# A change to a kernel

A Trainium2 kernel in raw Bass. Each change is traced through the code before it is run; then its result is given, and at the end why.

## The inputs

The reference program's inputs, by name, type and shape:

~~~text
x: float32 [3327, 128]
adj: float32 [3327, 3327]
L0_gnn_W: float32 [128, 128]
L0_gnn_b: float32 [128]
L1_gnn_cmt_weight: float32 [4096, 1]
L1_gnn_W: float32 [128, 128]
L1_gnn_a1: float32 [128, 1]
L1_gnn_a2: float32 [128, 1]
L2_gnn_node_weight: float32 [256, 128]
L2_gnn_node_bias: float32 [128]
L2_gnn_edge_weight: float32 [128, 128]
L2_gnn_edge_bias: float32 [128]
L3_gnn_gat_W: float32 [3, 128, 128]
L3_gnn_gat_a: float32 [3, 256, 1]
L3_gnn_edge_Wih: float32 [384, 128]
L3_gnn_edge_Whh: float32 [384, 128]
L3_gnn_edge_bih: float32 [384]
L3_gnn_edge_bhh: float32 [384]
L3_gnn_node_Wih: float32 [384, 128]
L3_gnn_node_Whh: float32 [384, 128]
L3_gnn_node_bih: float32 [384]
L3_gnn_node_bhh: float32 [384]
~~~

## The kernel

This version passes the check below. Parts that the changes do not touch are left out, as marked.

~~~python
from contextlib import ExitStack
import concourse.bass as bass
from concourse import mybir
from concourse.alu_op_type import AluOpType as ALU
ACT = mybir.ActivationFunctionType
AX = mybir.AxisListType
F32, BF16, F16, F8, I8, I32 = (mybir.dt.float32, mybir.dt.bfloat16, mybir.dt.float16, mybir.dt.float8e4,
                               mybir.dt.int8, mybir.dt.int32)
N, F = 3327, 128
P = 128
TILES = -(-N // P)
NP = TILES * P
GROUPS = TILES // 2
GW = 2 * P
CHUNKS = GROUPS
CW = 2 * GW
TURNED = 6
PLAIN = TILES - TURNED
SC = TURNED * P
# ... lines 20 to 25 stand in the diff
ALPHA = 0.2
EPS = 1e-5
FAR = -1e30
MAX_WIDTH = 512
BLOCKS = [(o, min(MAX_WIDTH, NP - o)) for o in range(0, NP, MAX_WIDTH)]
NB = len(BLOCKS)
BT = MAX_WIDTH // P
G3 = 3 * F
VR = 6 * HEADS
WIN = 128.0
WINDOWS = 14
# ... lines 37 to 39 left out
def program(nc, d, out):
    ctx = ExitStack()
    with ctx:
        def sb(name, shape, dt=F32):
            return ctx.enter_context(nc.sbuf_tensor(name, shape, dt))
        def sem(name):
            return ctx.enter_context(nc.semaphore(name))
        x = sb("x", [P, TILES, F])
        y = sb("y", [P, TILES, F])
        xT = sb("xT", [P, NP])
        es = sb("es", [P, TILES, F])
        es_flat = es[:].rearrange("p t f -> p (t f)")
        shared = sb("shared", [P, NP])
# ... lines 53 to 55 left out
        def piece(space, at, width):
            return space[:, at:at + width]
        pos8 = arena[:].bitcast(F8).rearrange("p (t n) -> p t n", t=TILES)
        E = [piece(arena, k * NP, NP) for k in range(3)]
        rows = [piece(arena, 3 * NP, NP), piece(ring_flat, 0, NP), piece(ring_flat, NP, NP)]
        half_ = lambda space, k: space[:, k * NP // 2:(k + 1) * NP // 2].bitcast(BF16)
# ... lines 62 to 68 stand in the diff
        EL = [es_flat, turned_tile[1], turned_tile[0], shared[:]]
        rp = xT
        mbc_general = [piece(arena, k * NP, NP) for k in (3, 4)]
        turned_general = piece(arena, 5 * NP, NP)
        x16 = shared[:].bitcast(F16).rearrange("p (t k f) -> p t k f", t=TILES, k=2)
# ... lines 74 to 80 left out
        spare = sb("spare", [P, MC + MC // 2])
        trash = piece(spare, MC, MC // 2).bitcast(BF16)
# ... lines 83 to 94 left out
        hb = sb("hb", [P, 2, F])
        ident = sb("ident", [P, P])
        nid = sb("nid", [P, P])
        ones = sb("ones", [P, P])
# ... lines 99 to 103 left out
        W0 = sb("W0", [P, F])
        W1 = sb("W1", [P, F])
        ub_flat = ub[:].rearrange("p a n -> p (a n)")
        W1T = piece(ub_flat, 0, F)
        gWT = piece(ub_flat, F, HEADS * F).rearrange("p (k f) -> p k f", k=HEADS)
# ... lines 109 to 117 stand in the diff
        gW = sb("gW", [P, HEADS, F])
        epsc = sb("epsc", [P, 1])
        padded = hb[:, 1, 0:64]
# ... lines 121 to 130 left out
        rs, sd, D, dg, mn, fin, less_gap, rz = (cols[:, k, :] for k in range(8))
# ... lines 132 to 139 left out
        row = sb("row", [1, 4])
        flag = sb("flag", [1, 4], I32)
# ... lines 142 to 155 left out
        ps = ctx.enter_context(nc.psum_tensor("ps", [P, 8, MAX_WIDTH], F32))
# ... lines 157 to 167 left out
        weights_in = sem("weights_in")
        x_in = sem("x_in")
        side_product = sem("side_product")
        yw_done = sem("yw_done")
        dot_done = sem("dot_done")
        gl_pre = sem("gl_pre")
# ... lines 174 to 181 stand in the diff
        tile_used = sem("tile_used")
        kept_used = sem("kept_used")
        quarter_out = sem("quarter_out")
        row_total = sem("row_total")
        last_block = sem("last_block")
        summed = sem("summed")
        checked = sem("checked")
        diag_done = sem("diag_done")
        small = sem("small")
        flag_ready = sem("flag_ready")
# ... lines 192 to 194 left out
        sd_done = sem("sd_done")
        D_done = sem("D_done")
        xs_done = sem("xs_done")
# ... lines 198 to 200 left out
        z_out = sem("z_out")
# ... lines 202 to 309 left out
        late_spaces = [one_space, LateCell(shared[:, NP // 2:NP // 2 + 8 * F], one_space),
                       LateCell(es_flat[:, 16 * F:24 * F], one_space)]
# ... lines 312 to 322 stand in the diff
        aside_strips = {0: piece(gru_flat, 0, SC), 22: piece(gru_flat, SC, SC), 1: piece(gb_flat, 0, SC), 2: piece(y_flat, MC, SC)}
        def strip(t):
            if t in aside_strips:
                return aside_strips[t]
            return piece(spare, (t - 23) * SC, SC) if t > 22 else piece(arena, (t - 1) * PITCH, SC)
# ... lines 328 to 332 left out
            return 16 * SLOT[:s + 1].count(SLOT[s])
        def nat_width(t):
# ... lines 335 to 348 stand in the diff
        R3 = R2 + NB * TILES
        RELU_TILES = list(range(2, TILES, 3))
        RP_ACT, FIRST = 5, 4
        PARTS = [(0, FIRST * MAX_WIDTH), (FIRST * MAX_WIDTH, NP)]
# ... lines 353 to 384 left out
        def ge(eng, s, value):
            if not isinstance(value, int) or value > 0:
                eng.wait_ge(s, value)
# ... lines 388 to 398 left out
        def chunks():
            for b, (o_, w) in enumerate(BLOCKS):
                for t in range(TILES):
# ... lines 402 to 408 stand in the diff
            for e in range(2):
# ... lines 410 to 438 stand in the diff
                    sp.wait_ge(checked, tile_checked(before))
                    sp.wait_ge(pos_done, patterned(before))
# ... lines 441 to 464 stand in the diff
            def layer2(general):
                if general:
                    for t in range(TILES):
# ... lines 468 to 472 left out
                        sp.dma_start(EL[0], d["adj"][t // 2, :, t % 2]).then_inc(gl_in, 16)
# ... lines 474 to 546 left out
        def _(pool):
            g_ = nc.gpsimd
            g_.memset(ones[:], 1.0).then_inc(consts, 1)
# ... lines 550 to 554 left out
            g_.memset(gs[:], 0.0).then_inc(consts, 1)
            g_.affine_select(out=lone[:], in_=ones[:, 0:1], compare_op=ALU.is_ge, fill=0.0, base=1 - P,
                             pattern=[[0, 1]], channel_multiplier=1).then_inc(consts, 1)
            for c in range(WINDOWS):
                g_.memset(wcount[:, c:c + 1], float(WINDOWS - c)).then_inc(consts, 1)
                g_.memset(wdown[:, c:c + 1], float(c)).then_inc(consts, 1)
            pool.wait_ge(consts, 5 + 2 * WINDOWS)
# ... lines 562 to 567 stand in the diff
                pool.wait_ge(y_done, g + 1)
                g_.tensor_tensor(yw[:, 2 * g:2 * g + 2], y[:, 2 * g:2 * g + 2], w2_row[:, None, :].to_broadcast([P, 2, F]),
                                 ALU.mult).then_inc(yw_done, 1)
            def layer2(general):
# ... lines 572 to 574 left out
                g_.tensor_copy(aside[:, :, None], x[:, :, F - 1:F]).then_inc(aside_done, 1)
                pool.wait_ge(aside_done, 1)
                g_.memset(x[:, :, F - 1:F], 1.0).then_inc(aside_done, 1)
                def add_pairs(lo, hi):
                    for k in range(lo, hi):
                        pool.wait_ge(z_out, 2 + GROUPS + k + 1)
                        g_.tensor_tensor(y[:, 2 * k:2 * k + 2], hb4[:, 2 * (k % 2):2 * (k % 2) + 2], x[:, 2 * k:2 * k + 2],
                                         ALU.add).then_inc(y_done, 1)
                for n, (lo, hi) in enumerate(((0, BY_TILE), (BY_TILE, TILES))):
# ... lines 584 to 587 left out
                    g_.tensor_copy(x[:, lo:hi, F - 1:F], aside[:, lo:hi, None]).then_inc(aside_done, 1)
# ... lines 589 to 621 left out
            for g in range(GROUPS):
                w = three_spaces[g % 3]
                pool.wait_ge(n_done, GROUPS + g + 1)
                g_.tensor_tensor(w.hm, x[:, 2 * g:2 * g + 2], w.n, ALU.subtract).then_inc(hm_done, 1)
        @block.scalar
        def _(act):
            A_ = nc.scalar.activation
            def copy_u(g):
                act.wait_ge(last_block, g // 2 + 1)
                ge(act, z_done, 2 + g - 1)
                A_(ub[:, g % 2, 0:GW], ps_flat[:, g * GW:(g + 1) * GW], ACT.Copy).then_inc(u_out, 1)
# ... lines 633 to 637 left out
            def roots(n, lo, hi):
                act.wait_ge(mv_done, n + 1)
                A_(std[:, lo:hi], var[:, lo:hi], ACT.Sqrt, bias=epsc[:], scale=1 / F).then_inc(root, 1)
            def turn_copy(n, b, bank, sums=None):
                o_, w = BLOCKS[b]
                act.wait_ge(turned, n + 1)
                if sums is None:
                    A_(xT[:, o_:o_ + w], ps[:, bank, 0:w], ACT.Copy).then_inc(xT_done, 1)
                    return
                real = min(w, N - o_)
                op = A_(xT[:, o_:o_ + real], ps[:, bank, 0:real], ACT.Copy, accum_out=sums[:, b:b + 1])
# ... lines 649 to 703 stand in the diff
                    dot(g - 3)
            roots(0, 0, TILES)
            for g in range(GROUPS - 3, GROUPS):
                dot(g)
            A_(zf[:, 0:1], ones[:, 0:1], ACT.Exp)
            def row_scores(b):
                o_, w = BLOCKS[b]
                act.wait_ge(f1_done, b + 1)
                A_(rp[:, o_:o_ + w], ps[:, b, 0:w], ACT.Relu, bias=spans[:, 0:1]).then_inc(rp_done, 1)
            for b in range(NB):
                turn_copy(b, b, TURN1[b], xs7)
                if b == 2:
                    act.wait_ge(small, GAP_READY)
# ... lines 717 to 722 left out
            def layer2(general):
                if general:
                    for b, (o_, w) in enumerate(BLOCKS):
                        act.wait_ge(gl_mm, b + 1)
                        A_(shared[:, o_:o_ + w], ps[:, b, 0:w], ACT.Copy).then_inc(gl_bc, 1)
# ... lines 728 to 889 left out
            def node():
# ... lines 891 to 897 left out
                for g in range(GROUPS):
                    act.wait_ge(u7_done, g + 1)
                    ge(act, g3_done, GROUPS + g - 1)
                    A_(ub[:, g % 2, 0:GW], NU(g % 2), ACT.Copy, scale=1.0 / HEADS).then_inc(u7_out, 1)
# ... lines 902 to 909 left out
                act.wait_ge(small, OUT_READY)
                for t in range(OUT_VE, TILES):
                    A_(x[:, t], y[:, t], ACT.Identity, scale=rstd[:, t:t + 1], bias=diff[:, t:t + 1]).then_inc(x_rest, 1)
# ... lines 913 to 917 left out
        def _(pe):
            mm = nc.tensor.matmul
# ... lines 920 to 932 stand in the diff
                    last = mm(Z(par)[:, tt], lhsT=ub[:, par, tt * P:(tt + 1) * P], rhs=w, start=True, stop=True)
                last.then_inc(z_done, 1)
            def turn(first, before, banks):
                for b, (o_, w) in enumerate(BLOCKS):
                    pe.wait_ge(x_done, first + (o_ + w) // P)
                    if b >= len(banks):
                        pe.wait_ge(xT_done, before + b + 1 - len(banks))
# ... lines 940 to 968 stand in the diff
                at = t % BT * P
                def itself():
                    mm(ps[:, b, at:at + P], lhsT=scaled[:, s % 8], rhs=ident[:], start=False, stop=False)
                if not start and t // BT == b:
                    itself()
                moving = strip(t)[:, o_ - MC:o_ - MC + w] if o_ >= MC else tile_space[SLOT[s]][:, o_:o_ + w]
                op = mm(ps[:, b, 0:w], lhsT=scaled[:, s % 8], rhs=moving, start=start, stop=stop)
# ... lines 976 to 995 stand in the diff
                    if b == 0:
                        pe.wait_ge(tile_in[SLOT[s]], tile_count(s))
# ... lines 998 to 1008 stand in the diff
                for s in range(LAST_STEPS, TILES):
                    if b == 0:
                        pe.wait_ge(xs_done, s + 1)
                        pe.wait_ge(tile_in[SLOT[s]], tile_count(s))
# ... lines 1013 to 1023 stand in the diff
            product(0, GROUPS - 1, (GROUPS - 1) % 2, W0[:], Z0)
            def keep_busy(bank, rhs, times):
# ... lines 1026 to 1031 stand in the diff
                mm(ps[:, b, 0:w], lhsT=w12[:, 0:1].to_broadcast([P, P]), rhs=xT[:, o_:o_ + w], start=True, stop=True).then_inc(f1_done, 1)
            for b, (o_, w) in enumerate(BLOCKS):
# ... lines 1034 to 1036 left out
                for q in range(w // P):
                    last = nc.tensor.transpose(ps[:, TURN1[b], q * P:(q + 1) * P], x[:, o_ // P + q], ident[:])
                last.then_inc(turned, 1)
                if b == 1:
                    pe.wait_ge(small, FM_READY)
                    nc.tensor.transpose(ps[0:2, 7, P:2 * P], fm, ident[:]).then_inc(side_product, 1)
                if b == 2:
                    pe.wait_ge(small, FR_READY)
                    mm(ps[:, 7, 2 * P:2 * P + 2], lhsT=ones[0:2, :], rhs=fr[:, 2:4], start=True, stop=True).then_inc(side_product, 1)
# ... lines 1046 to 1048 left out
            def layer2(general):
                if general:
                    pe.wait_ge(gl_pre, 1)
                    mm(ps[:, 7, 0:P], lhsT=ones[:], rhs=hb[:, 0], start=True, stop=True).then_inc(gl_row, 1)
# ... lines 1053 to 1112 left out
            def after_layer2(negative):
                def layer3(negative):
                    def product3(b):
# ... lines 1116 to 1123 left out
                        for tt, t in enumerate(tiles_of(b)):
                            for k, (u, w) in enumerate(parts):
                                last = mm(ps[:, 6 + b % 2, tt * P:(tt + 1) * P], lhsT=u[:, b % 2, tt * P:(tt + 1) * P],
# ... lines 1127 to 1157 left out
                def gate_products(k, u, cut, xcut):
                    ge(pe, g_out, k - 1)
                    par = k % 2
                    for tt in range(2):
# ... lines 1162 to 1166 left out
                        last = mm(gt[:, F:G3], lhsT=ut, rhs=gru[:, 0, 0:2 * F], start=False, stop=True)
# ... lines 1168 to 1247 left out
                def turn_sums(b):
                    pe.wait_ge(sw_out, b + 1)
                    ge(pe, win_done, b - 1)
                    for tt, t in enumerate(tiles_of(b)):
                        last = nc.tensor.transpose(ps[:, 2 + b % 2, tt * P:(tt + 1) * P], binned[:, b % 2, tt * P:(tt + 1) * P], ident[:])
# ... lines 1253 to 1275 left out
                def heads(general):
                    if general:
# ... lines 1278 to 1280 left out
                        for k in range(HEADS):
# ... lines 1282 to 1289 left out
                            with pe.Fori(0, GROUPS) as g:
                                for tt in range(2):
                                    i = k * TILES + g * 2 + tt
                                    pe.wait_ge(fb_ve, i * 18 + 11)
                                    for b in range(NB):
                                        for q, t in enumerate(tiles_of(b)):
                                            last = nc.tensor.transpose(ps[:, b, q * P:(q + 1) * P], E[1][:, t * P:(t + 1) * P], ident[:])
                                        last.then_inc(fb_pe, 1)
                                    pe.wait_ge(fb_ve, i * 18 + 18)
                                    for t in range(TILES):
                                        last = mm(ps[:, 7, 0:P], lhsT=x[:, t], rhs=turned_general[:, t * P:(t + 1) * P], start=(t == 0),
# ... lines 1301 to 1305 left out
                    def head_product(k, b, bank):
# ... lines 1307 to 1309 left out
                        for tt, t in enumerate(tiles_of(b)):
                            last = mm(ps[:, bank, tt * P:(tt + 1) * P], lhsT=UT[:, t * P:(t + 1) * P], rhs=gW[:, k], start=True,
                                      stop=True)
                        last.then_inc(zh_done, 1)
                    for k in range(HEADS):
                        for t in range(TILES):
                            n = k * TILES + t
                            pe.wait_ge(q_ready, n + 1)
                            for b, (o_, w) in enumerate(BLOCKS):
# ... lines 1319 to 1327 left out
                                last = mm(ps[:, b, 0:w], lhsT=x[:, t], rhs=E[n % 3][:, o_:o_ + w], start=(t == 0), stop=(t == TILES - 1))
# ... lines 1329 to 1333 left out
                def node():
                    def node_gates(g):
# ... lines 1336 to 1342 left out
                        for tt in range(2):
# ... lines 1344 to 1347 left out
                            last = mm(gt[:, F:4 * F], lhsT=ut, rhs=gru[:, 2], start=False, stop=True)
                        last.then_inc(g3_done, 1)
                    for g in range(GROUPS):
# ... lines 1351 to 1353 left out
                        for tt in range(2):
                            last = nc.tensor.transpose(NU(g % 2)[:, tt * P:(tt + 1) * P], es[:, g * 2 + tt], ident[:])
# ... lines 1356 to 1375 left out
        def _(ve):
            v = nc.vector
            steps = [0]
            def step(ins):
                ins.then_inc(small, 1)
                steps[0] += 1
                ve.wait_ge(small, steps[0])
            ve.sem_inc(z_out, 2)
# ... lines 1384 to 1390 stand in the diff
                check(steps[0], DIAG_READY)
                step(v.tensor_tensor(W1x[:, 0:F], W1[:], ps[:, 7, P:2 * P], ALU.subtract))
                step(v.tensor_copy(W1x[:, F:F + 1], lone[:]))
                step(v.tensor_reduce(selE[:], selE4[:].rearrange("p a q -> p q a"), AX.X, ALU.add))
            def late_steps():
                ve.wait_ge(side_product, LATE_PRODUCTS)
# ... lines 1397 to 1410 left out
            def w2_steps():
                ve.wait_ge(side_product, W2_SPREAD)
                step(v.tensor_copy(w2_row, ps[:, 7, 3 * P:4 * P]))
                check(steps[0], W2_READY)
                step(v.tensor_reduce(w2_sum, w2_row, AX.X, ALU.add))
                step(v.tensor_scalar(w2_sum, w2_sum, -1.0, None, ALU.mult))
# ... lines 1417 to 1422 left out
            def scale(n):
                t = TILES - 1 - n
                if n == 0:
                    ve.wait_ge(x_in, 16)
                if n == STRIP_TILES:
                    ve.wait_ge(x_in, 32)
                if n == 8:
                    ve.wait_ge(kept_used, STRIP_TILES - 1)
                ge(ve, tile_used, n - 7)
                ve.wait_ge(sd_done, n + 1)
                v.reciprocal(D[:, t:t + 1], sd[:, t:t + 1]).then_inc(D_done, 1)
                ve.wait_ge(D_done, n + 1)
# ... lines 1435 to 1450 stand in the diff
                v.tensor_scalar(pos8[:, t, 0:MC], tile_space[SLOT[s]], 0.0, None, ALU.is_gt, saturate=False).then_inc(pos_done, 1)
# ... lines 1452 to 1458 stand in the diff
                v.tensor_scalar(pos8[:, t, MC:], strip(t), 0.0, None, ALU.is_gt, saturate=False).then_inc(pos_done, 1)
            def add_column(s):
                t = TILES - 1 - s
                if t < 3:
                    ve.sem_inc(added, 1)
# ... lines 1464 to 1466 left out
                ge(ve, added, s)
                if s == 0:
# ... lines 1469 to 1479 stand in the diff
                    for n in range(STRIP_TILES - 1) if s == STRIP_TILES - 1 else ():
                        strip_pattern(n)
# ... lines 1482 to 1510 stand in the diff
                    op = v.bn_stats(stats[:, 2 * g + tt], y[:, 2 * g + tt])
                op.then_inc(st_done, 1)
# ... lines 1513 to 1532 left out
            def split_x(c):
                cut = slice(2 * c, 2 * c + 2)
                ve.wait_ge(x_done, TILES + 2 * c + 2)
                v.tensor_copy(x16[:, cut, 0], x[:, cut]).then_inc(x16_done, 1)
# ... lines 1537 to 1542 stand in the diff
                if t == 3:
                    step(v.tensor_tensor(f2, f2, rstd, ALU.mult))
                if t == 4:
                    v.tensor_reduce(fm[:, 0:1], f2, AX.X, ALU.max)
# ... lines 1547 to 1550 left out
                if t == 9:
                    ve.wait_ge(side_product, SPAN_TURNED)
# ... lines 1553 to 1556 left out
                if t == 15:
                    ve.wait_ge(side_product, SPAN_SPREAD)
                    step(v.tensor_copy(spans, ps[:, 7, 2 * P:2 * P + 2]))
                if t == 16:
                    step(v.tensor_tensor(row[0:1, 2:3], spans[0:1, 0:1], spans[0:1, 1:2], ALU.add))
                    v.tensor_scalar(flag[0:1, 1:2], row[0:1, 2:3], SPAN, None, ALU.is_le)
                    v.scalar_tensor_tensor(flag[0:1, BOTH:BOTH + 1], row[0:1, 2:3], SPAN, flag[0:1, 0:1], ALU.is_le,
                                           ALU.min).then_inc(flag_ready, 1)
# ... lines 1565 to 1570 left out
            def finish0(g):
# ... lines 1572 to 1574 left out
                op.then_inc(z_out, 1)
                if g:
                    statistics0(g - 1)
# ... lines 1578 to 1583 stand in the diff
            variances(GROUPS, 0, TILES)
            inverse_roots(0, 0, TILES)
# ... lines 1586 to 2057 left out
DIAG_READY = 3
W1_READY = 4
W2_READY = 7
MIN_READY = 11
# ... lines 2062 to 2079 left out
def kernel(**inputs):
# ... lines 2081 to 2086 left out
    adj = np.pad(get("adj"), ((0, pad), (0, pad)))
    adjT = adj.T
    wide = np.pad(adjT, ((0, 0), (0, NB * MAX_WIDTH - NP)))
    xin = np.pad(get("x"), ((0, pad), (0, 0)))
    heads = get("L3_gnn_gat_W")
    arrays = {
# ... lines 2093 to 2099 stand in the diff
        "W1": get("L1_gnn_W"),
        "W1T": get("L1_gnn_W").T,
        "a12": np.concatenate([get("L1_gnn_a1"), get("L1_gnn_a2")], axis=1),
# ... lines 2103 to 2119 left out
~~~

## The check

Each version is built for the chip and then run in the instruction-level simulator with its race detector on. The run must end, and the outputs must be finite and agree with the reference within bounds. A version can fail by a data race, a semaphore race, a deadlock, NaN or inf, wrong values, a read of memory that it has not written, or a refusal by the build. The simulator fills memory that was never written with NaN and refuses most reads of bytes that still belong to an earlier tile. The race detector takes semaphore waits and drains, with what follows from them, as order. Queue order serves between TensorE's matmuls and transposes, except in the row-tile case below; on another engine it does not order a compute instruction's write after an earlier compute instruction's read, whatever the distance. It also counts as data races, when nothing orders them, two engines on one PSUM bank and 32-partition quadrant, reads included; two matmuls from different row tiles of one tiling mode into one bank and quadrant; and two Pool instructions in which different Q7 cores both read or both write the same 16 partitions, the cores being counted from each operand's start partition. A wait on an engine's compute instruction covers its earlier compute instructions. Most reads of SBUF or PSUM bytes last written under another tensor's name are refused, padding included.

## Change 1, to the kernel above

~~~diff
--- before.py
+++ after.py
@@ -20,6 +20,7 @@
 MC = NP - SC
 PITCH = NP // 4
 STRIP_TILES = TURNED
+PAIRS = STRIP_TILES // 2
 TAIL = 3
 LAST_STEPS = TILES - TAIL
 HEADS = 3
@@ -62,7 +63,8 @@
         tops = [half_(shared, 0), half_(arena, 8), half_(arena, 9)]
         below = [half_(arena, 10 + k) for k in range(3)]
         UT = shared
-        nat = [shared[:], xT[:]]
+        wide = [shared[:], xT[:]]
+        narrow = [piece(space, k * NP // 2, NP // 2) for space in (xT, shared) for k in range(2)]
         y_flat = y[:].rearrange("p t f -> p (t f)")
         S = piece(y_flat, 0, MC)
         turned_tile = [piece(ring_flat, 0, NP), piece(ring_flat, NP, NP)]
@@ -109,9 +111,10 @@
         a1 = piece(ub_flat, 4 * F, 2)
         ga = piece(ub_flat, 4 * F + 2, 2 * HEADS).rearrange("p (k a) -> p k a", a=2)
         b2_two = piece(ub_flat, 5 * F, 2 * F).rearrange("p (k f) -> p k f", k=2)
-        quarters = piece(ub_flat, 5 * F, 2 * F).rearrange("p (k f) -> p k f", k=2)
+        quarters = piece(ub_flat, 5 * F, 2 * F)
         w2_diag = piece(ub_flat, 7 * F, F)
         w2_row = hb[:, 1]
+        own_cut = [hb[:, 0], piece(ub_flat, 3 * F, F)]
         yw = shared[:].rearrange("p (t f) -> p t f", t=TILES)
         w12 = sb("w12", [P, 2])
         W2 = sb("W2", [P, 3, F])
@@ -174,8 +177,9 @@
         gl_row = sem("gl_row")
         late_in = sem("late_in")
         consts = sem("consts")
-        strips_in = [sem(f"strips_in{n}") for n in range(STRIP_TILES)]
-        nat_in = [sem("nat_in0"), sem("nat_in1")]
+        strips_in = [sem(f"strips_in{k}") for k in range(PAIRS)]
+        nat_in = [sem(f"nat_in{k}") for k in range(4)]
+        diag_cut = sem("diag_cut")
         pos_done = sem("pos_done")
         added = sem("added")
         tile_in = [sem(f"tile_in{k}") for k in range(4)]
@@ -312,11 +316,11 @@
         LATE_AT = [3, 9, 15]
         three_spaces = [Cells(ring_flat[:, 16 * F * n:16 * F * (n + 1)]) for n in range(3)]
         state_weights = gb[:, 1].rearrange("p a f -> p (a f)")
-        WEIGHTS_A_TILE, WEIGHTS_AT, W2_AT = 4, 8, 12
+        WEIGHTS_FIRST = 3
         W1_PRODUCTS, W2_SPREAD, FLAG_ROW, SPAN_TURNED, SPAN_SPREAD, LATE_PRODUCTS = range(1, 7)
         OUT_VE, OUT_MID = 14, 20
         CONSTS = 6 + 2 * WINDOWS
-        W_EARLY, W_LATE = 16 * 5, 16 * 13
+        W_FIRST, W_EARLY, W_LATE = 16 * 3, 16 * 2, 16 * 15
         gru_flat = gru[:].rearrange("p a f -> p (a f)")
         arena_rows = arena[:].rearrange("p (t w) -> p t w", t=TILES)
         gb_flat = gb[:].rearrange("p e a f -> p (e a f)")
@@ -335,14 +339,30 @@
             return min(t + 3, TILES) * P
         def added_width(t):
             return min(t - 2, PLAIN) * P
+        NARROW = 15
+        def nat_at(n):
+            return wide[n % 2] if n < NARROW else narrow[(n - NARROW) % 4]
+        def nat_before(n):
+            return n - 2 if n < NARROW else min(max(n - 4, 13 if n < NARROW + 2 else 14), n - 2)
+        def nat_count(n):
+            return 16 * ((n - STRIP_TILES) // 4 + 1)
         def total_count(n):
-            return 2 * n + 2 if n < STRIP_TILES else STRIP_TILES + n + 1
+            return 2 * (n // 2) + 2 if n < STRIP_TILES else STRIP_TILES + (n - STRIP_TILES) + 1
         def patterned(s):
             return s + 1 if s < STRIP_TILES - 1 else 2 * s + 2
+        PIECES = 6
+        def pair_pieces(k):
+            at = SC - GW * (k + 1)
+            yield arena_rows[:, 2:12, at:at + GW]
+            yield arena_rows[:, 12:21, at:at + GW]
+            yield piece(spare, 0, 3 * SC).rearrange("p (a w) -> p a w", a=3)[:, :, at:at + GW]
+            yield piece(gru_flat, 0, 2 * SC).rearrange("p (a w) -> p a w", a=2)[:, :, at:at + GW]
+            yield strip(1)[:, None, at:at + GW]
+            yield strip(2)[:, None, at:at + GW]
+        def pair_checked(k):
+            return (k + 1) * PIECES + 2 * k
         def tile_checked(s):
-            return s + 1 if s < STRIP_TILES - 1 else 2 * s + 2
-        def strip_checked(s):
-            return STRIP_TILES + s if s < STRIP_TILES else 2 * s + 1
+            return PIECES * min(s // 2 + 1, PAIRS) + s + 1
         def columns_added(t):
             return TILES - (t + 3)
         R2 = 0
@@ -402,7 +422,7 @@
                     yield b * TILES + t, b, t, o_, w
         @block.sync
         def _(sp):
-            early = [(dst, d[name]) for dst, name in ((W0[:], "W0"), (W1[:], "W1"), (W1T, "W1T"), (a1, "a12"))]
+            early = [(dst, d[name]) for dst, name in ((W1[:], "W1"), (W1T, "W1T"), (a1, "a12"), (W0[:], "W0"))]
             early += [(b0[:], d["b0"].to_broadcast([P, F]))]
             late = [(dst, d[name]) for dst, name in ((W2[:], "W2"), (gW[:], "gW"), (gWT, "gWT"), (ga, "ga"), (gru[:], "gru"))]
             late += [(b2_two[:, 0], d["b2"][0:1].to_broadcast([P, F])), (b2_two[:, 1], d["b2"][1:2].to_broadcast([P, F]))]
@@ -410,29 +430,22 @@
                 late += [(gb[:, e, 1:4].rearrange("p a f -> p (a f)"), d["gbi"][e:e + 1].to_broadcast([P, G3])),
                          (stage[:, e], d["gbh"][e:e + 1, F:].to_broadcast([P, 2 * F])),
                          (gb[:, e, 0], d["gbh"][e:e + 1, 0:F].to_broadcast([P, F]))]
-            assert 16 * len(early) == W_EARLY and 16 * len(late) == W_LATE
-            def strip_load(n):
-                at = (TURNED - 1 - n) * P
-                src = d["adjC"][n]
-                ends = gru_flat[:, 0:2 * SC].rearrange("p (a w) -> p a w", a=2)
-                two = src.rearrange("p (a b) f -> p a b f", a=2)
-                for dst, src_ in ((arena_rows[:, 2:21, at:at + P], src[:, 3:22]),
-                                  (spare[:, 0:3 * SC].rearrange("p (a w) -> p a w", a=3)[:, :, at:at + P], src[:, 23:26]),
-                                  (ends[:, 0, at:at + P], src[:, 0]), (ends[:, 1, at:at + P], src[:, 22]),
-                                  (strip(1)[:, at:at + P], src[:, 1]), (strip(2)[:, at:at + P], src[:, 2])):
-                    sp.dma_start(dst, src_).then_inc(strips_in[n], 16)
+            assert 16 * WEIGHTS_FIRST == W_FIRST and 16 * len(early) == W_FIRST + W_EARLY and 16 * (len(early) - WEIGHTS_FIRST + len(late)) == W_LATE
+            def pair_load(k):
+                src = d["adjC"][k]
+                tiles = (slice(3, 13), slice(13, 22), slice(23, 26), slice(0, 23, 22), slice(1, 2), slice(2, 3))
+                for dst, of in zip(pair_pieces(k), tiles):
+                    sp.dma_start(dst, src[:, of]).then_inc(strips_in[k], 16)
             def nat_load(n):
                 t = TILES - 1 - n
-                if n == STRIP_TILES + 1:
-                    sp.wait_ge(x_in, 32)
                 if n >= STRIP_TILES + 2:
-                    sp.wait_ge(diag_done, 2 * (n - 2) + 1)
-                sp.dma_start(nat[n % 2][:, 0:nat_width(t)], d["adj"][t // 2, :, t % 2, 0:nat_width(t)]).then_inc(nat_in[n % 2], 16)
+                    sp.wait_ge(diag_cut, nat_before(n) + 1)
+                sp.dma_start(nat_at(n)[:, 0:nat_width(t)], d["adj"][t // 2, :, t % 2, 0:nat_width(t)]).then_inc(nat_in[n % 4], 16)
             def tile_load(s):
                 before = SLOT_BEFORE[s]
                 if s == 8:
                     sp.wait_ge(kept_used, STRIP_TILES - 1)
-                    sp.wait_ge(checked, tile_checked(STRIP_TILES - 1))
+                    sp.wait_ge(checked, pair_checked(PAIRS - 1))
                     sp.wait_ge(pos_done, patterned(STRIP_TILES))
                 if before is not None:
                     sp.wait_ge(tile_used, before + 1)
@@ -441,24 +454,24 @@
                     sp.wait_ge(added, before + 1)
                 sp.dma_start(tile_space[SLOT[s]], d["adjR"][TILES - 1 - s, :, 0:MC]).then_inc(tile_in[SLOT[s]], 16)
             sp.sem_inc(ring_free, CHUNKS)
-            strip_load(0)
+            pair_load(0)
             sp.dma_start(x[:, PLAIN:], d["x"][:, PLAIN:]).then_inc(x_in, 16)
-            strip_load(1)
+            for dst, src in early[0:WEIGHTS_FIRST]:
+                sp.dma_start(dst, src).then_inc(weights_in, 16)
             tile_load(0)
-            strip_load(2)
             tile_load(1)
-            strip_load(3)
+            pair_load(1)
             tile_load(2)
-            strip_load(4)
-            strip_load(5)
             tile_load(3)
+            pair_load(2)
             sp.dma_start(x[:, 0:PLAIN], d["x"][:, 0:PLAIN]).then_inc(x_in, 16)
             for s in range(4, TILES):
                 if s + 2 < TILES:
                     nat_load(s + 2)
                 tile_load(s)
-                for dst, src in early[WEIGHTS_A_TILE * (s - 5):WEIGHTS_A_TILE * (s - 4)] if s >= 5 else []:
-                    sp.dma_start(dst, src).then_inc(weights_in, 16)
+                if s == STRIP_TILES:
+                    for dst, src in early[WEIGHTS_FIRST:]:
+                        sp.dma_start(dst, src).then_inc(late_in, 16)
             sp.wait_ge(y_done, GROUPS)
             for dst, src in late:
                 sp.dma_start(dst, src).then_inc(late_in, 16)
@@ -562,6 +575,16 @@
             g_.affine_select(out=selE4[:], in_=selE4[:], compare_op=ALU.is_ge, fill=0.0, base=2,
                              pattern=[[32, 4], [3, 2 * HEADS]], channel_multiplier=-1)
             g_.tensor_scalar(nid[:], ident[:], -1.0, 1.0, ALU.mult, ALU.add).then_inc(consts, 1)
+            for n in range(TILES):
+                t = TILES - 1 - n
+                if n < STRIP_TILES:
+                    pool.wait_ge(strips_in[n // 2], 16 * PIECES)
+                    own = strip(t)[:, t * P - MC:(t + 1) * P - MC]
+                else:
+                    pool.wait_ge(summed, n - STRIP_TILES + 1)
+                    own = nat_at(n)[:, t * P:(t + 1) * P]
+                ge(pool, diag_done, n - 1)
+                g_.tensor_tensor(own_cut[n % 2], own, ident[:], ALU.mult).then_inc(diag_cut, 1)
             for g in range(GROUPS):
                 if g == 0:
                     pool.wait_ge(small, W2_READY)
@@ -649,55 +672,50 @@
                 if real < w:
                     op = A_(xT[:, o_ + real:o_ + w], ps[:, bank, real:w], ACT.Copy)
                 op.then_inc(xT_done, 1)
-            def quarter_copy(n):
-                act.wait_ge(row_total, 2 * n + 1)
-                A_(quarters[:, n % 2], ps[:, 7, n % 2 * P:(n % 2 + 1) * P], ACT.Copy).then_inc(quarter_out, 1)
+            def totals(t, many):
+                return ps[:, 7, 2 * P + 2 * t:2 * P + 2 * (t + many)].rearrange("p (a b) -> p a b", b=2)[:, :, 0]
+            def pair_roots(k):
+                t = TILES - 2 - 2 * k
+                act.wait_ge(row_total, 2 * k + 1)
+                A_(quarters, ps[:, 7, 0:GW], ACT.Copy).then_inc(quarter_out, 1)
+                act.wait_ge(row_total, 2 * k + 2)
+                A_(sd[:, t:t + 2], totals(t, 2), ACT.Sqrt, bias=ones[:, 0:1], scale=1 / 32).then_inc(sd_done, 2)
             def row_root(n):
                 t = TILES - 1 - n
                 act.wait_ge(row_total, total_count(n))
-                total = ps[:, 7, 2 * P + 2 * t:2 * P + 2 * t + 1]
-                if n < STRIP_TILES:
-                    A_(sd[:, t:t + 1], total, ACT.Sqrt, bias=ones[:, 0:1], scale=1 / 32).then_inc(sd_done, 1)
-                else:
-                    act.wait_ge(summed, n - STRIP_TILES + 1)
-                    A_(sd[:, t:t + 1], total, ACT.Sqrt, bias=rs[:, t:t + 1]).then_inc(sd_done, 1)
+                act.wait_ge(summed, n - STRIP_TILES + 1)
+                A_(sd[:, t:t + 1], totals(t, 1), ACT.Sqrt, bias=rs[:, t:t + 1]).then_inc(sd_done, 1)
             def row_sums(n):
                 t = TILES - 1 - n
-                act.wait_ge(nat_in[n % 2], (n - STRIP_TILES) // 2 * 16 + 16)
-                part = nat[n % 2][:, 0:nat_width(t)]
+                act.wait_ge(nat_in[n % 4], nat_count(n))
+                part = nat_at(n)[:, 0:nat_width(t)]
                 A_(part, part, ACT.Copy, accum_out=rs[:, t:t + 1]).then_inc(summed, 1)
             def tile_check(s):
                 t = TILES - 1 - s
                 act.wait_ge(tile_in[SLOT[s]], tile_count(s))
-                ge(act, checked, tile_checked(s) - 1)
+                act.wait_ge(checked, tile_checked(s) - 1)
                 A_(trash, tile_space[SLOT[s]], ACT.Relu, scale=-1.0, accum_out=below_zero[:, t:t + 1]).then_inc(checked, 1)
-            def strip_check(s):
-                t = TILES - 1 - s
-                act.wait_ge(checked, strip_checked(s) - 1)
-                A_(trash[:, 0:SC], strip(t), ACT.Relu, scale=-1.0, accum_out=mn[:, t:t + 1]).then_inc(checked, 1)
+            def pair_check(k):
+                for j, part in enumerate(pair_pieces(k)):
+                    ge(act, checked, pair_checked(k) - PIECES + j)
+                    wide_ = part.shape[1] * GW
+                    A_(trash[:, 0:wide_].rearrange("p (a w) -> p a w", w=GW), part, ACT.Relu, scale=-1.0,
+                       accum_out=mn[:, k * PIECES + j:k * PIECES + j + 1]).then_inc(checked, 1)
             act.wait_ge(consts, 1)
-            quarter_copy(0)
-            row_root(0)
-            quarter_copy(1)
-            row_root(1)
-            tile_check(0)
-            for s in range(1, STRIP_TILES - 1):
-                quarter_copy(s + 1)
-                row_root(s + 1)
-                if s == STRIP_TILES - 2:
+            for k in range(PAIRS):
+                pair_roots(k)
+                if k == PAIRS - 1:
+                    row_sums(STRIP_TILES)
+                pair_check(k)
+                if k < PAIRS - 1:
+                    tile_check(2 * k)
+                    tile_check(2 * k + 1)
+            for s in range(STRIP_TILES - 2, TILES):
+                if s >= STRIP_TILES - 1 and s + 2 < TILES:
                     row_sums(s + 2)
+                tile_check(s)
+                if s + 2 < TILES:
                     row_root(s + 2)
-                tile_check(s)
-            for n in range(STRIP_TILES):
-                act.wait_ge(strips_in[n], 96)
-                strip_check(n)
-            for s in range(STRIP_TILES - 1, TILES):
-                if s + 2 < TILES:
-                    row_sums(s + 2)
-                    row_root(s + 2)
-                if s >= STRIP_TILES:
-                    strip_check(s)
-                tile_check(s)
             for g in range(GROUPS):
                 copy_u(g)
                 if g >= 3:
@@ -920,13 +938,15 @@
             pe.sem_inc(z_done, 2)
             pe.wait_ge(consts, CONSTS)
             def weight_products():
-                pe.wait_ge(weights_in, W_EARLY)
+                pe.wait_ge(weights_in, W_FIRST)
                 mm(ps[:, 7, 0:2], lhsT=W1T, rhs=a1, start=True, stop=True)
                 mm(ps[:, 7, P:2 * P], lhsT=lone[:].to_broadcast([P, P]), rhs=W1[:], start=True, stop=True).then_inc(side_product, 1)
             def spread_w2():
                 pe.wait_ge(small, DIAG_READY)
                 mm(ps[:, 7, 3 * P:4 * P], lhsT=ones[:], rhs=w2_diag, start=True, stop=True).then_inc(side_product, 1)
             def product(seq, g, par, w, Z):
+                if g == 0:
+                    pe.wait_ge(late_in, W_EARLY)
                 pe.wait_ge(u_out, seq * GROUPS + g + 1)
                 pe.wait_ge(z_out, seq * GROUPS + g + (2 if is_(g, 0) else 1))
                 for tt in range(2):
@@ -940,29 +960,29 @@
                     for q in range(w // P):
                         last = nc.tensor.transpose(ps[:, banks[b % len(banks)], q * P:(q + 1) * P], x[:, o_ // P + q], ident[:])
                     last.then_inc(turned, 1)
-            def quarter_sums(n):
-                at = (TURNED - 1 - n) * P
-                pe.wait_ge(strips_in[n], 96)
-                ge(pe, sd_done, n)
+            def pair_totals(k):
+                at = SC - GW * (k + 1)
+                pe.wait_ge(strips_in[k], 16 * PIECES)
+                ge(pe, sd_done, 2 * k)
+                if k == 1:
+                    pe.wait_ge(small, W2_READY)
                 for q in range(TILES):
                     part = 32 * (q % 4)
-                    last = mm(ps[part:part + 32, 7, n % 2 * P:(n % 2 + 1) * P], lhsT=ones[:, 0:32], rhs=strip(q)[:, at:at + P],
-                              start=(q < 4), stop=(q >= TILES - 4))
+                    last = mm(ps[part:part + 32, 7, 0:GW], lhsT=ones[:, 0:32], rhs=strip(q)[:, at:at + GW], start=(q < 4),
+                              stop=(q >= TILES - 4))
+                last.then_inc(row_total, 1)
+                pe.wait_ge(quarter_out, k + 1)
+                for tt in range(2):
+                    t = TILES - 2 - 2 * k + tt
+                    last = mm(ps[:, 7, 2 * P + 2 * t:2 * P + 2 * t + 2], lhsT=quarters[:, tt * P:(tt + 1) * P], rhs=ones[:, 0:2],
+                              start=True, stop=True)
                 last.then_inc(row_total, 1)
             def total(n):
                 t = TILES - 1 - n
-                ge(pe, sd_done, n)
-                if n == WEIGHTS_AT + 2:
-                    pe.wait_ge(small, W1_READY)
-                if n == W2_AT + 2:
-                    pe.wait_ge(small, W2_READY)
-                if n < STRIP_TILES:
-                    pe.wait_ge(quarter_out, n + 1)
-                    rows_ = quarters[:, n % 2]
-                else:
-                    pe.wait_ge(added, columns_added(t))
-                    rows_ = S[:, t * P:(t + 1) * P]
-                mm(ps[:, 7, 2 * P + 2 * t:2 * P + 2 * t + 2], lhsT=rows_, rhs=ones[:, 0:2], start=True, stop=True).then_inc(row_total, 1)
+                pe.wait_ge(sd_done, n)
+                pe.wait_ge(added, columns_added(t))
+                mm(ps[:, 7, 2 * P + 2 * t:2 * P + 2 * t + 2], lhsT=S[:, t * P:(t + 1) * P], rhs=ones[:, 0:2], start=True,
+                   stop=True).then_inc(row_total, 1)
             def column(s, b, start=False, stop=False):
                 t = TILES - 1 - s
                 o_, w = BLOCKS[b]
@@ -976,20 +996,18 @@
                 if start and t // BT == b:
                     itself()
                 return op
-            quarter_sums(0)
-            total(0)
-            quarter_sums(1)
             for s in range(LAST_STEPS):
-                if s < STRIP_TILES - 1 and s:
-                    quarter_sums(s + 1)
-                if s == WEIGHTS_AT:
-                    pe.wait_ge(sd_done, s + 2)
+                if s < STRIP_TILES and s % 2 == 0:
+                    pair_totals(s // 2)
+                if s == 0:
+                    pe.wait_ge(sd_done, 2)
                     weight_products()
-                if s == W2_AT:
-                    pe.wait_ge(sd_done, s + 2)
+                if s == 1:
                     spread_w2()
-                if s == STRIP_TILES - 1:
+                if s == STRIP_TILES - 2:
                     for k in range(STRIP_TILES - 1):
+                        if k == STRIP_TILES - 2:
+                            pe.wait_ge(xs_done, k + 1)
                         column(k, 5, start=(k == 0)).then_inc(kept_used, 1)
                 pe.wait_ge(xs_done, s + 1)
                 for k, b in enumerate((6, 0, 1, 2, 3, 4) if s < STRIP_TILES - 1 else (5, 6, 0, 1, 2, 3, 4)):
@@ -998,11 +1016,8 @@
                     op = column(s, b, start=(s == 0))
                     if b == 4:
                         op.then_inc(tile_used, 1)
-                    if k == 2:
-                        if s < STRIP_TILES - 1:
-                            total(s + 1)
-                        if s >= STRIP_TILES - 2:
-                            total(s + 2)
+                    if k == 2 and s >= STRIP_TILES - 2:
+                        total(s + 2)
                     if k == 5 and s == LAST_STEPS - 1:
                         total(s + 3)
             for b in range(NB):
@@ -1013,11 +1028,7 @@
                     op = column(s, b, stop=(s == TILES - 1))
                 op.then_inc(last_block, 1)
                 if b == 0:
-                    pe.wait_ge(small, MIN_READY)
                     pe.wait_ge(sd_done, TILES)
-                    mm(ps[0:1, 7, 2 * P:3 * P], lhsT=fin[:, 0:1], rhs=ident[:], start=True, stop=True).then_inc(side_product, 1)
-                if b == 1:
-                    pe.wait_ge(flag_ready, 1)
                 if b:
                     for g in (2 * b - 2, 2 * b - 1):
                         product(0, g, g % 2, W0[:], Z0)
@@ -1026,6 +1037,9 @@
                 for _ in range(times):
                     mm(ps[:, bank, :], lhsT=ident[:], rhs=rhs, start=True, stop=True)
             keep_busy(3, xT[:, 0:MAX_WIDTH], 5)
+            pe.wait_ge(z_out, 2 + GROUPS)
+            pe.wait_ge(small, MIN_READY)
+            mm(ps[0:1, 7, 2 * P:3 * P], lhsT=fin[:, 0:1], rhs=ident[:], start=True, stop=True).then_inc(side_product, 1)
             def spread_f1(b):
                 o_, w = BLOCKS[b]
                 pe.wait_ge(xT_done, b + 1)
@@ -1384,7 +1398,7 @@
             step(v.memset(epsc[:], EPS))
             ve.wait_ge(consts, CONSTS)
             def weight_steps():
-                ve.wait_ge(weights_in, W_EARLY)
+                ve.wait_ge(weights_in, W_FIRST)
                 ve.wait_ge(side_product, W1_PRODUCTS)
                 step(v.tensor_copy(w12[:], ps[:, 7, 0:2]))
                 step(v.tensor_scalar(w2_diag, ident[:], w12[:, 1:2], None, ALU.mult))
@@ -1435,16 +1449,8 @@
                 v.tensor_scalar(scaled[:, n % 8], x[:, t], D[:, t:t + 1], None, ALU.mult).then_inc(xs_done, 1)
             def scan(n):
                 t = TILES - 1 - n
-                if n < STRIP_TILES:
-                    ve.wait_ge(strips_in[n], 96)
-                    own = strip(t)[:, t * P - MC:(t + 1) * P - MC]
-                else:
-                    ve.wait_ge(summed, n - STRIP_TILES + 1)
-                    own = nat[n % 2][:, t * P:(t + 1) * P]
-                ge(ve, diag_done, 2 * n)
-                v.tensor_tensor(hb[:, 0], own, ident[:], ALU.mult).then_inc(diag_done, 1)
-                ve.wait_ge(diag_done, 2 * n + 1)
-                v.tensor_reduce(dg[:, t:t + 1], hb[:, 0], AX.X, ALU.add).then_inc(diag_done, 1)
+                ve.wait_ge(diag_cut, n + 1)
+                v.tensor_reduce(dg[:, t:t + 1], own_cut[n % 2], AX.X, ALU.add).then_inc(diag_done, 1)
             def tile_pattern(s):
                 t = TILES - 1 - s
                 ve.wait_ge(tile_in[SLOT[s]], tile_count(s))
@@ -1452,7 +1458,7 @@
             def row_clear(s):
                 ve.wait_ge(tile_used, min(s, LAST_STEPS))
                 ve.wait_ge(kept_used, STRIP_TILES - 1)
-                ve.wait_ge(checked, strip_checked(s - 1))
+                ve.wait_ge(checked, pair_checked(PAIRS - 1))
                 ve.wait_ge(pos_done, 2 * s)
             def strip_pattern(s):
                 t = TILES - 1 - s
@@ -1469,11 +1475,14 @@
                     v.tensor_scalar(S, tile_space[SLOT[s]], lone[:], None, ALU.add).then_inc(added, 1)
                 else:
                     v.tensor_tensor(S[:, 0:w], S[:, 0:w], tile_space[SLOT[s]][:, 0:w], ALU.add).then_inc(added, 1)
-            scale(0)
             for s in range(TILES):
+                if s < STRIP_TILES - 1 and s % 2 == 0:
+                    scale(s)
+                    scale(s + 1)
+                if s == 0:
+                    weight_steps()
                 if s < STRIP_TILES - 1:
                     tile_pattern(s)
-                    scale(s + 1)
                     add_column(s)
                 else:
                     add_column(s)
@@ -1482,29 +1491,25 @@
                     row_clear(s)
                     strip_pattern(s)
                     tile_pattern(s)
-                if s < STRIP_TILES - 1:
+                if s == 0:
+                    w2_steps()
+                if s < STRIP_TILES - 2:
                     scan(s)
                 if s == STRIP_TILES - 2:
+                    scan(s)
                     scan(s + 1)
-                if s == WEIGHTS_AT:
-                    weight_steps()
-                if s == W2_AT:
-                    w2_steps()
                 if STRIP_TILES - 2 <= s < TILES - 2:
                     scan(s + 2)
                     if s < LAST_STEPS:
                         scale(s + 2)
                     if s == LAST_STEPS - 1:
                         scale(s + 3)
-            ve.wait_ge(diag_done, 2 * TILES)
+            ve.wait_ge(diag_done, TILES)
             ve.wait_ge(checked, tile_checked(TILES - 1))
-            v.tensor_reduce(fin[:, 0:1], mn[:, :], AX.X, ALU.max)
+            v.tensor_reduce(fin[:, 0:1], mn[:, 0:PAIRS * PIECES], AX.X, ALU.max)
             step(v.tensor_reduce(fin[:, 1:2], below_zero[:, :], AX.X, ALU.max))
             step(v.scalar_tensor_tensor(fin[:, 0:1], fin[:, 1:2], -1.0, fin[:, 0:1], ALU.mult, ALU.subtract))
             check(steps[0], MIN_READY)
-            ve.wait_ge(side_product, FLAG_ROW)
-            step(v.tensor_reduce(row[0:1, 0:1], ps[0:1, 7, 2 * P:3 * P], AX.X, ALU.min))
-            v.tensor_scalar(flag[0:1, 0:1], row[0:1, 0:1], 0.0, None, ALU.is_ge).then_inc(flag_ready, 1)
             def statistics0(g):
                 ve.wait_ge(y_done, g + 1)
                 for tt in range(2):
@@ -1537,6 +1542,10 @@
                 ve.wait_ge(x16_done, 2 * c + 1)
                 v.tensor_tensor(x16[:, cut, 1], x[:, cut], x16[:, cut, 0], ALU.subtract).then_inc(x16_done, 1)
             def column_scores(t):
+                if t == 1:
+                    ve.wait_ge(side_product, FLAG_ROW)
+                    step(v.tensor_reduce(row[0:1, 0:1], ps[0:1, 7, 2 * P:3 * P], AX.X, ALU.min))
+                    v.tensor_scalar(flag[0:1, 0:1], row[0:1, 0:1], 0.0, None, ALU.is_ge).then_inc(flag_ready, 1)
                 if t == 2:
                     ve.wait_ge(dot_done, GROUPS)
                     step(v.scalar_tensor_tensor(f2, mean, w2_sum, mn, ALU.mult, ALU.add))
@@ -1578,6 +1587,7 @@
                 ve.wait_ge(z_out, 2 + g + 1)
                 v.scalar_tensor_tensor(y[:, 2 * g:2 * g + 2], summed0[:, g % 2 * 2:g % 2 * 2 + 2], 0.0, x[:, 2 * g:2 * g + 2],
                                        ALU.max, ALU.add).then_inc(y_done, 1)
+            ve.wait_ge(late_in, W_EARLY)
             for g in range(GROUPS):
                 finish0(g)
             statistics0(GROUPS - 1)
@@ -2093,7 +2103,7 @@
         "adj": adj.reshape(GROUPS, 2, P, NP).transpose(0, 2, 1, 3),
         "adjB": wide.reshape(TILES, P, NB, MAX_WIDTH).transpose(2, 0, 1, 3),
         "adjR": adjT.reshape(TILES, P, NP),
-        "adjC": adjT.reshape(TILES, P, TILES, P)[:, :, :PLAIN - 1:-1].transpose(2, 1, 0, 3),
+        "adjC": adjT.reshape(TILES, P, GROUPS, GW)[:, :, :GROUPS - 1 - PAIRS:-1].transpose(2, 1, 0, 3),
         "x": xin.reshape(TILES, P, F).transpose(1, 0, 2),
         "W0": get("L0_gnn_W"),
         "b0": get("L0_gnn_b")[None],
~~~

### Trace

1. Hunks, in order.
- Constants: `PAIRS`=3. `nat` becomes `wide`, plus four half-size `narrow` spaces. `quarters` is flat (ub 5F..7F). `own_cut` is hb[:,0] and ub 3F..4F.
- Semaphores: 3 `strips_in`, 4 `nat_in`, new `diag_cut`. `W_FIRST`=48, `W_EARLY`=32, `W_LATE`=240.
- Helpers: `nat_at`, `nat_before`, `nat_count`, `total_count`, `pair_pieces`, `pair_checked`, `tile_checked`.
- SP: pair loads, weights split between `weights_in` and `late_in`, x_in wait dropped.
- Pool: diagonal products into `own_cut`.
- ACT: `pair_roots`, `pair_check`, new order.
- PE: `pair_totals` in bank 7, `weight_products` at s=0, `spread_w2` at s=1, flag row moved after `keep_busy`.
- VE: scales in pairs, weight steps at s=0, `scan` reduced to the reduction, flag reduction moved to `column_scores(1)`.
- Host: `adjC` regrouped in 256-column groups.

2. Host layout. `[:, :, :GROUPS - 1 - PAIRS:-1]` takes groups 12, 11, 10. After the transpose the shape is [3, 128, 26, 256]. Pair 0 goes to `at`=512, pair 2 to `at`=0. Tiles 3..12 match arena rows 2..11, tiles 13..21 match rows 12..20, and `slice(0, 23, 22)` gives tiles 0 and 22. Six DMAs of 16 give 96 = `16 * PIECES`.

3. Do the natural tiles overwrite each other? n=15 is tile 10, width 13*128=1664 = NP/2, so it fits. n=15 and n=16 use the halves of xT, last held by n=13; `nat_before` gives 13 for both. n=17 and 18 wait for 14, and n=19 for 15. Each `diag_cut` follows `summed`, so ACT's in-place copy is covered too. `nat_in`: n=6 waits 16 on semaphore 2, n=10 waits 32 there. n+4 is issued only after cut n or later, so the counts do not mix.

4. Is `own_cut` reused safely? Pool at n waits `diag_done` >= n-1, which scan(n-2) meets; scan(n) waits `diag_cut` n+1. n=0, 1 need nothing, n=2 needs 1, n=25 needs 24. ub 3F..4F lies clear of W1T (0..F) and a1 (4F), and gWT arrives only after `y_done` 13. Pool reads two SBUF operands, which is legal. Do strip patterns overwrite strips that Pool still reads? VE's scan(5) at s=4 waits `diag_cut` 6, ahead of the first `strip_pattern` at s=5.

5. ACT counts. pair_check(0) brings `checked` to 6, tiles 0 and 1 to 7 and 8, pair 1 to 14, tiles 2 and 3 to 16, pair 2 to 22, tile 4 to 23. `tile_checked(4)`=18+5=23 and `pair_checked(2)`=22 agree. The largest piece is 10*256=2560 bf16, exactly `trash`. mn takes 18 columns out of 26, and all 18 are reduced.

6. Deadlock? PE s=0: `pair_totals(0)` gives row_total 1, ACT copies, `quarter_out` 1, totals give row_total 2, then sd_done 2. VE scales 0 and 1. At s=2, pair 1 needs small 7, reached through side_product 2 (PE s=1) and VE's `w2_steps` at s=0. At s=4, pair 2 gives sd_done 6 and scales 4, 5. total(6) needs `added` 4, from VE s=0..3; `total_count(6)`=7 matches. No cycle appears.

7. Weights split: `late_in` reaches 32 from W0 and b0. The late loads wait for `y_done` 13, which comes after VE's wait for 32, and PE's product 0 also waits for 32. 2+13 DMAs make 240.

8. Bank 7 at the new positions. Pair k=0 writes columns 0..255 and the totals; PE then waits sd_done 2, so ACT has finished. `weight_products` writes columns 0..1 and P..2P-1, side_product 1. VE then runs:
`step(v.tensor_copy(w12[:], ps[:, 7, 0:2]))`, small 2;
`step(v.tensor_scalar(w2_diag, ...))`, small 3;
`step(v.tensor_tensor(W1x[:, 0:F], W1[:], ps[:, 7, P:2 * P], ALU.subtract))`, small 4.
So VE still reads bank 7, all four quadrants, after small has reached 3.

9. What holds `spread_w2` back? It has only `pe.wait_ge(small, DIAG_READY)`, that is 3, and then writes `ps[:, 7, 3 * P:4 * P]` over all partitions. Columns differ, but the bank and quadrants are the same. The Trainium skill's PSUM page counts a TensorE write beside a VectorE read in one bank and quadrant as a collision even at disjoint columns.

10. Does another wait close this? The removed `total` had `if n == WEIGHTS_AT + 2: pe.wait_ge(small, W1_READY)` at s=8, ahead of the spread at s=12. That wait went with the block. Between `weight_products` and the spread, PE now waits only for xs_done 1 and tile_in of slot 0. VE issues scale(0) and scale(1) before `weight_steps`, so xs_done says nothing about the W1x read. `tile_in` comes from the SP queue, whose tile_load(0) has no wait on VE. The next PE wait on small, W2_READY=7 in `pair_totals(1)`, is after the spread. Nothing orders the W1x read and the spread matmul. The six column matmuls of s=0 may separate them in time, but they are not an order.

11. Step count: epsc 1, w12 2, w2_diag 3, W1x 4, its last column 5, selE 6, w2_row 7. These agree with DIAG_READY 3, W1_READY 4 and W2_READY 7, so the reading in step 8 stands.

12. Moved flag row: PE waits z_out 15 and small 11, so products and VE's reads of Z are finished. At t=16 VE reads flag[0:1,0:1], written at t=1; the `step` at t=2 waits on a later VE instruction and covers it. Whether `TURN1` uses bank 7 before that read is in left-out lines and is not judged.

13. `quarters` is now a single buffer. ACT's second copy waits row_total 3, which follows PE's matmuls that read the first, so it is ordered.

14. Weighing: counts, layouts and buffer reuse hold. The one fault found is the bank 7 pair, VE's W1x read against PE's `spread_w2` write, left unordered once the W1_READY wait is gone. It is met early, at s=0/1, ahead of any output. The forecast is a data race by PSUM bank conflict.

Verdict before the run: it fails with a data race (chance of passing: 8 in 100).

### Result

The version failed with a data race.

~~~text
PsumBankConflict: PSUM bank conflict (core 0): PE WRITE(ps) and the earlier DVE READ(ps) both use PSUM bank 7, partitions 0-31, and nothing orders them: the earlier instruction is DVE instruction #8 and engine PE is only synchronized with DVE instructions through #7.
Prior Instruction I-16740 : DVE TensorTensor wait:S[small]>=3 out=[dt.float32@W1x_set:[[129, 128], [1, 128]]] in=[dt.float32@W1_set:[[128, 128], [1, 128]], dt.float32@ps_set+3712:[[4096, 128], [1, 128]]] op=AluOpType.subtract  update:S[small]++1
Current Instruction I-3859 :  PE Matmult wait:S[small]>=3 out=[dt.float32@ps_set+3968:[[4096, 128], [1, 128]]] in=[dt.float32@ub_set+896:[[1024, 128], [1, 128]], dt.float32@ones_set:[[128, 128], [1, 128]]] start_tensor_calc=True stop_tensor_calc=True tile_size=(128, 128) tile_position=(0, 0)  update:S[side_product]++1
~~~

## Trying a fix

Steps 8 to 10 already found this fault. DVE instruction #8 is the `W1x` subtraction, which waits for small>=3 and raises it to 4. PE's write at ps offset 3968 is `spread_w2`, held only by `DIAG_READY`, hence "only through #7". It has to wait for `W1_READY`.

~~~diff
--- before.py
+++ after.py
@@ -943,5 +943,5 @@
                 mm(ps[:, 7, P:2 * P], lhsT=lone[:].to_broadcast([P, P]), rhs=W1[:], start=True, stop=True).then_inc(side_product, 1)
             def spread_w2():
-                pe.wait_ge(small, DIAG_READY)
+                pe.wait_ge(small, W1_READY)
                 mm(ps[:, 7, 3 * P:4 * P], lhsT=ones[:], rhs=w2_diag, start=True, stop=True).then_inc(side_product, 1)
             def product(seq, g, par, w, Z):
~~~

`small` reaches 4 only when the `W1x` subtraction has completed, and that also covers `w2_diag`. VE needs only `side_product` 1 to get there, which PE gives at s=0, so no cycle arises. The following bank 7 writes wait for `W2_READY` or `sd_done`. The remaining risk is a later fault hidden by this early one, above all around the moved flag row and the reused spaces, where some lines are left out. Chance of passing: 82 in 100.

The patched version passed the check.

The pass confirms that waiting for `W1_READY` orders the two accesses; the patched version was not run on a chip. The patch cures the fault and gives up the overlap of the spread, and of the PE work behind it, with the subtraction. One statement of the forecast is too narrow: besides `side_product` 1, VE needs `ve.wait_ge(weights_in, W_FIRST)` and, in `scale(0)` and `scale(1)` ahead of it, `x_in` 16 and `sd_done` 2. None of these waits for the spread, so its conclusion that no cycle arises holds.

## Why change 1 failed

Two engines may not be on one PSUM bank and 32-partition quadrant unordered, even at disjoint columns; the Trainium skill's PSUM page states this and the check applies it. Before the change, `total(10)` ran at s=8 with the wait for `W1_READY`, ahead of the spread at s=12. On a chip, overlapping accesses raise `PSUM_COLLISION` and the read can return wrong data; whether these overlap was not run.

The trace in hindsight. The forecast was right, and steps 8 to 10 decided it. Step 11's counts 3, 4 and 7 hold. Step 10 counts six column matmuls at s=0, but `column(0, 6)` also runs `itself()`, so there are seven; the verdict does not depend on it. Step 12 left `TURN1` open because its value stands in left-out lines, and step 10 took `tile_load(0)` to have no wait on VE although the values of `SLOT_BEFORE` are not printed. The pass of the patched version shows that the check finds no further fault, there or elsewhere.

To carry over. When a PE write to a PSUM bank is moved or a wait ahead of it is deleted, list every access by another engine to that bank in the quadrants written, at any column. Check that the remaining waits order each one against the write, for example by a semaphore value that the last earlier access or a later compute instruction of its engine raises. A wait for the producer of the operand alone need not do so.
